# A change to a kernel

A Trainium2 kernel in Tile for eight cores. Each change is traced through the code before it is run; then its result is given, and at the end why.

## The inputs

From the reference program:

~~~python
kernel_name = 'mk_adj_preln_d2_adj_r2_c37f3e'
~~~

The reference program's inputs, by name, type and shape, before any split over the cores:

~~~text
x: bfloat16 [64, 128, 128]
adj: bfloat16 [128, 128]
L0_gnn_Wg0: bfloat16 [128, 128]
L0_gnn_bg0: bfloat16 [128]
L0_gnn_Wg1: bfloat16 [128, 128]
L0_gnn_bg1: bfloat16 [128]
L0_gnn_Wih: bfloat16 [4, 512, 128]
L0_gnn_Whh: bfloat16 [4, 512, 128]
L0_gnn_bih: bfloat16 [4, 512]
L0_gnn_bhh: bfloat16 [4, 512]
L1_gnn_W1: bfloat16 [256, 128]
L1_gnn_b1: bfloat16 [256]
L1_gnn_g1: bfloat16 [256]
L1_gnn_be1: bfloat16 [256]
L1_gnn_W2: bfloat16 [128, 256]
L1_gnn_b2: bfloat16 [128]
L1_gnn_g2: bfloat16 [128]
L1_gnn_be2: bfloat16 [128]
~~~

## The kernel

This version passes the check below. Parts that the changes do not touch are left out, as marked.

~~~python
from contextlib import ExitStack
from concourse import mybir, bass
from concourse.libnrt import (
    PhysicalAddress,
    get_dma_mask_from_physical,
    logical_to_physical_core_id,
)
BF = mybir.dt.bfloat16
F16 = mybir.dt.float16
F32 = mybir.dt.float32
I32 = mybir.dt.int32
AF = mybir.ActivationFunctionType
OP = mybir.AluOpType
ET = mybir.EngineType
NODE = 128
GROUPS = [list(range(8))]
EPS = 1e-5
RS_SEED, RS_A, RS_B = 1594953875.3161333, -2.25330519, 2.28251879
SLOT_GATE = (1, 0, 2, 3)
F_, I_, G_, O_ = range(4)
AHEAD = ("p", "q")
BON = (1500, 1200, 300, 0)
MIDB = 0
FXE = ("ACT",) * 4
XC_ENG = ("DVE", "POOL", "POOL", "POOL")
LN_SETS = ((0,), (1,), (2,), (3,))
WIN = 0
HOLD = 0.3
GAP = 0
def input_shard_spec():
    return {"x": (("core_a", "core_b", "hbm"), None, None)}
def _phys(node_id):
    return [logical_to_physical_core_id(k, node_id, trn_type="TRN2") for k in range(NODE)]
class Bank:
    def __init__(self, shy):
        self.shy, self.keep, self.slot, self.left, self.end = shy, False, None, 0, 0.0
    def __call__(self):
        return self.ap
class Op:
    pass
class Sched:
    LAT = {
# ... lines 43 to 45 left out
    def __init__(self):
        self.ops, self.writers, self.avail, self.banks = [], {}, {}, []
    def bank(self, shy=False):
        b = Bank(shy)
        self.banks.append(b)
        return b
    def op(self, eng, cost, fn, r=(), w=(), ps=(), bonus=0):
        o = Op()
        o.eng = eng if isinstance(eng, dict) else {eng: cost}
        o.fn, o.r, o.w, o.ps, o.bonus = fn, tuple(r), tuple(w), tuple(ps), bonus
        o.deps, o.users, o.ext = set(), [], 0.0
        for k in o.r:
            o.ext = max(o.ext, self.avail.get(k, 0.0))
            for d in self.writers.get(k, ()):
                o.deps.add(d)
        for b in o.ps:
            b.left += 1
        for d in o.deps:
            d.users.append(o)
        for k in o.w:
            self.writers.setdefault(k, []).append(o)
        o.idx = len(self.ops)
        self.ops.append(o)
        return o
    def lat(self, a, b):
        return self.LAT.get((a, b), 200 if a == "PE" else 160)
    def run(self, psum, t0=0.0):
        for o in reversed(self.ops):
            c = min(o.eng.values())
# ... lines 75 to 83 left out
        def place(b):
            opts = [i for i in range(8) if slots[i] is None]
            if b.shy and len(opts) < 3:
                return None
            return min(((freed[i], i) for i in opts), default=None)
# ... lines 89 to 135 left out
        for o in sorted(order, key=lambda o: (o.start, o.idx)):
            o.fn(o.on)
        self.makespan = max(free.values())
def kernel(tc, ins, outs):
    nc = tc.nc
    P = 128
    ins = {k: (v if isinstance(v, bass.AP) else v[tuple(slice(None) for _ in v.shape)]) for k, v in ins.items()}
    NG = 2
    GB = 4
    R = GB * P
    NS = 4
    SB = 2
    H = SB * P
    ENG = {"PE": nc.tensor, "ACT": nc.scalar, "DVE": nc.vector, "POOL": nc.gpsimd}
    with ExitStack() as es:
        const = es.enter_context(tc.tile_pool(name="const", bufs=1))
        psp = es.enter_context(tc.tile_pool(name="psp", bufs=1, space=bass.MemoryType.PSUM))
        psum = [psp.tile([P, 512], F32, name=f"ps{i}") for i in range(8)]
        count = [0]
        def T(shape, dt, name):
            count[0] += 1
            return const.tile(shape, dt, name=f"{name}_{count[0]}")
        xs = [T([P, GB, P], BF, "xs") for g in range(NG)]
        xsrc = ins["x"].rearrange("(g b) t d -> g t b d", g=NG)
        adj = T([P, P], BF, "adj")
        wg = [T([P, P], BF, "wg") for k in range(2)]
# ... lines 162 to 168 left out
        w2 = T([P, 2, P], BF, "w2")
        xp = [T([P, 4, P], BF, "xp") for g in range(NG)]
        wih_src = ins["L0_gnn_Wih"].rearrange("p (g m) h -> m p g h", g=4)
        whh_src = ins["L0_gnn_Whh"].rearrange("p (g m) h -> m p g h", g=4)
        for t in bg:
            nc.vector.memset(t[:], 0.0)
        nc.sync.dma_start(out=xs[0][:, 0:2], in_=xsrc[0][:, 0:2])
        nc.sync.dma_start(out=adj[:], in_=ins["adj"])
        nc.sync.dma_start(out=xs[0][:, 2:4], in_=xsrc[0][:, 2:4])
        nc.sync.dma_start(out=wg[0][:], in_=ins["L0_gnn_Wg0"])
        nc.sync.dma_start(out=bg[0][0:1, :], in_=ins["L0_gnn_bg0"].unsqueeze(0))
        nc.sync.dma_start(out=xs[1][:], in_=xsrc[1])
        nc.sync.dma_start(out=wg[1][:], in_=ins["L0_gnn_Wg1"])
        nc.sync.dma_start(out=bg[1][0:1, :], in_=ins["L0_gnn_bg1"].unsqueeze(0))
        nc.sync.dma_start(out=wih[:, 0], in_=wih_src[:, 0])
        nc.sync.dma_start(out=bihr[:], in_=ins["L0_gnn_bih"].rearrange("p (g m) -> (p g) m", g=4))
        nc.sync.dma_start(out=bhhr[:], in_=ins["L0_gnn_bhh"].rearrange("p (g m) -> (p g) m", g=4))
        for p in range(1, 4):
            nc.sync.dma_start(out=wih[:, p], in_=wih_src[:, p])
            nc.sync.dma_start(out=whh[:, p], in_=whh_src[:, p])
        nc.sync.dma_start(out=w1[:], in_=ins["L1_gnn_W1"].rearrange("(k c) d -> c k d", k=2))
        nc.sync.dma_start(out=w2[:], in_=ins["L1_gnn_W2"].rearrange("o (k c) -> o k c", k=2))
        nc.sync.dma_start(out=gbr[0:2], in_=ins["L1_gnn_g1"].rearrange("(k c) -> k c", k=2))
        nc.sync.dma_start(out=gbr[2:4], in_=ins["L1_gnn_be1"].rearrange("(k c) -> k c", k=2))
        nc.sync.dma_start(out=gbr[4:5], in_=ins["L1_gnn_g2"].unsqueeze(0))
        nc.sync.dma_start(out=gbr[5:6], in_=ins["L1_gnn_be2"].unsqueeze(0))
        for g in range(NG):
            nc.sync.dma_start(
                out=xp[g][:],
                in_=ins["x"].flatten().rearrange("(g p j d) -> g p j d", g=NG, p=P, j=4)[g],
            )
        S = Sched()
        S.avail = {
            "xs0": 2500, "adj": 2800, "xs1": 3100, "wg0": 3500, "bg0": 3800, "xs2": 4500, "xs3": 4500, "wg1": 4600, "bg1": 4900,
            "wih0": 5400, "bih": 5900, "wih1": 7000, "whh1": 7800, "wih2": 8600, "whh2": 9400,
            "wih3": 10200, "whh3": 11000, "w1": 11400, "w2": 11600, "gbr": 13000, "xp": 14500,
        }
        def mm(out, lhsT, rhs, start, stop):
            nc.tensor.matmul(out, lhsT=lhsT, rhs=rhs, start=start, stop=stop)
        def evac(e, out, in_, relu=False):
            if e == "ACT":
                nc.scalar.activation(out, in_, AF.Relu if relu else AF.Copy)
            elif relu:
                nc.vector.tensor_scalar(out, in_, 0.0, None, OP.max)
            else:
                nc.vector.tensor_copy(out, in_)
        def ev(n):
            return {"ACT": 51 + 0.833 * n, "DVE": 68 + 1.04 * n}
        def pe(n):
            return 0.5 * n + 5
        def dve(n, mode):
            return 64 + n * {1: 1.04, 2: 0.52, 4: 0.26}[mode]
        def rsqrt(S, key, out, v, n, bonus=0):
            y = T([P, n], F32, "rs_y")[:]
            t = T([P, n], F32, "rs_t")[:]
            u = T([P, n], F32, "rs_u")[:]
            q = T([P, n], F32, "rs_q")[:]
            V = nc.vector
            S.op("DVE", 71, lambda e: V.tensor_scalar(y.bitcast(I32), v.bitcast(I32), -0.5, RS_SEED, OP.mult, OP.add),
                 [key + "v"], [key + "y"], bonus=bonus)
            if n == 1:
                S.op("DVE", 73, lambda e: V.scalar_tensor_tensor(u, y, v, y, OP.mult, OP.mult),
                     [key + "y"], [key + "u"], bonus=bonus)
            else:
                S.op("DVE", 73, lambda e: V.tensor_tensor(t, y, y, OP.mult), [key + "y"], [key + "t"], bonus=bonus)
                S.op("DVE", 73, lambda e: V.tensor_tensor(u, t, v, OP.mult), [key + "t"], [key + "u"], bonus=bonus)
            S.op("DVE", 73, lambda e: V.scalar_tensor_tensor(q, u, RS_A, u, OP.add, OP.mult),
                 [key + "u"], [key + "q"], bonus=bonus)
            S.op("DVE", 73, lambda e: V.scalar_tensor_tensor(out, q, RS_B, y, OP.add, OP.mult),
                 [key + "q", key + "y"], [key + "o"], bonus=bonus)
        dummy = T([P, 1], F32, "dummy")
        warm = T([P, 512], BF, "warm")
        idf = T([P, P], F32, "idf")
        idb = T([P, P], BF, "idb")
        idb2 = T([P, P], BF, "idb2")
        idc = T([P, P], BF, "idc")
        ones = T([P, 1], BF, "ones")
        id4 = T([P, 4, P], BF, "id4")
        zg = T([P, 4, 8, 256], BF, "zg")
        msg1 = T([P, 2, 3], F32, "msg1")
        msg2 = T([P, 3], F32, "msg2")
        BIG = 1e6
        S.op("DVE", 60, lambda e: nc.vector.memset(dummy[:], 0.0), (), ["dummy"], bonus=BIG)
        S.op("ACT", 1400, lambda e: nc.scalar.activation(dummy[:], dummy[:], AF.Sigmoid), ["dummy"], (), bonus=BIG)
        S.op("DVE", 274, lambda e: nc.vector.memset(warm[:], 0.0), (), ["warm"], bonus=BIG)
        S.op("DVE", 10, lambda e: nc.vector.memset(ones[:], 1.0), (), ["ones"], bonus=BIG)
        S.op("POOL", 1100, lambda e: nc.gpsimd.memset(idf[:], 0.0), (), ["idf0"], bonus=BIG)
        S.op("POOL", 350, lambda e: nc.gpsimd.affine_select(
            out=idf[:], in_=idf[:], compare_op=OP.not_equal, fill=1.0, base=0,
            pattern=[[-1, P]], channel_multiplier=1), ["idf0"], ["idf"], bonus=BIG)
        S.op("DVE", 135, lambda e: nc.vector.tensor_copy(idb[:], idf[:]), ["idf"], ["idb"], bonus=BIG)
        S.op("DVE", 135, lambda e: nc.vector.tensor_scalar(idb2[:], idf[:], 2.0, None, OP.mult), ["idf"], ["idb2"])
        S.op("DVE", 135, lambda e: nc.vector.tensor_scalar(idc[:], idf[:], -1.0 / P, None, OP.add), ["idf"], ["idc"])
        wb = S.bank()
        wb2 = S.bank()
        def idle_mm(b, at):
            S.avail[f"t{at}"] = at
            S.op("PE", 132, lambda e: mm(b()[:, 0:256], warm[:, 0:P], warm[:, 0:256], True, True),
                 ["warm", f"t{at}"], (), [b], bonus=-1e6)
        for i in range(21):
            idle_mm(wb, 300 + 220 * i)
        for i in range(12):
            idle_mm(wb, 5000 + 330 * i)
        adjT = T([P, P], BF, "adjT")
        rs2 = T([P, 2, P], BF, "rs2")
        b1 = S.bank()
        S.op("PE", 107, lambda e: mm(b1()[:, 0:P], adj[:], idb[:], True, True), ["adj", "idb"], ["adjTp"], [b1], bonus=5000)
        S.op(ev(P), 0, lambda e: evac(e, adjT[:], b1()[:, 0:P]), ["adjTp"], ["adjT"], [b1], bonus=5000)
        S.op("DVE", 70, lambda e: nc.vector.memset(rs2[:], 0.0), (), ["rs2z"], bonus=BIG)
        b2 = S.bank()
        S.op("PE", 107, lambda e: mm(b2()[0:1, 0:P], ones[:], adjT[:], True, True), ["adjT", "ones"], ["rsp"], [b2])
        S.op("ACT", 270, lambda e: evac(e, rs2[0:1], b2()[0:1, 0:P].unsqueeze(1).to_broadcast([1, 2, P])),
             ["rsp", "rs2z"], ["rs2"], [b2])
        wT = {}
        def weights(p, src, w, early=False):
            t = T([P, 4, P], BF, f"wT{p}{src}")
            wT[p, src] = t
            b = S.bank()
            first = 1 if p == 0 else 0
            def tr(e):
                for s in range(first, 4):
                    mm(b()[:, s * P : (s + 1) * P], w[:, p, SLOT_GATE[s], :], (idb2 if s == G_ else idb)[:],
                       s == first, s == 3)
            def cp(e):
                evac(e, t[:, first:4, :].rearrange("p s m -> p (s m)"), b()[:, first * P :])
            n = (4 - first) * P
            S.op("PE", pe(n), tr, [f"w{src}h{p}" if src == "i" else f"whh{p}", "idb", "idb2"], [f"wTp{p}{src}"], [b])
            S.op(ev(n), 0, cp, [f"wTp{p}{src}"], [f"wT{p}{src}"], [b])
        biasT = T([P, 4, 4], F16, "biasT")
        gbT = T([P, 6], F32, "gbT")
        bb_ = S.bank()
        def bias_mm(e):
            mm(bb_()[:, 0:16], bihr[:], idb[0:16, 0:16], True, False)
            mm(bb_()[:, 0:16], bhhr[:], idb[0:16, 0:16], False, True)
        def bias_cp(e):
            v = bb_()[:, 0:16].rearrange("p (l g) -> p l g", g=4)
            nc.vector.tensor_copy(biasT[:, :, 1:4:2], v[:, :, 0:4:3])
            nc.vector.tensor_copy(biasT[:, :, 0], v[:, :, 1])
            nc.vector.tensor_scalar(biasT[:, :, 2], v[:, :, 2], 2.0, None, OP.mult)
        S.op("PE", 30, bias_mm, ["bih", "idb"], ["biasp"], [bb_])
        S.op("DVE", 215, bias_cp, ["biasp"], ["bias"], [bb_])
        gbb = S.bank()
        S.op("PE", 10, lambda e: mm(gbb()[:, 0:6], gbr[:], idb[0:6, 0:6], True, True), ["gbr", "idb"], ["gbp"], [gbb], bonus=-1e5)
        S.op("DVE", 71, lambda e: nc.vector.tensor_copy(gbT[:], gbb()[:, 0:6]), ["gbp"], ["gbT"], [gbb])
        xc = [T([P, GB, P], F16, "xc") for g in range(NG)]
        hT = [T([P, R], F16, "hT") for g in range(NG)]
        zT = [T([P, R], BF, "zT") for g in range(NG)]
        def bonus(s):
            return BON[s]
        def head_ln(ss):
            n = SB * len(ss)
            B = bonus(ss[0])
# ... lines 321 to 325 left out
            for i in range(n):
                s = ss[i // SB]
                x = xs[s // 2][:, 2 * (s % 2) + i % SB, :]
                S.op("DVE", 202, lambda e, i=i, x=x: nc.vector.bn_stats(st[:, i, :], x), [f"xs{s}"], [k + f"st{i}"], bonus=B)
                S.op("DVE", 75, lambda e, i=i: nc.vector.bn_aggr(mv[:, i, :], st[:, i, :]),
                     [k + f"st{i}"], [k + f"mv{i}"], bonus=B)
            S.op("DVE", 71, lambda e: nc.vector.tensor_scalar(ve[:], mv[:, :, 1], EPS, None, OP.add),
                 [k + f"mv{i}" for i in range(n)], [k + "v"], bonus=B)
            rsqrt(S, k, rstd[:], ve[:], n, bonus=B)
            for i in range(n):
# ... lines 336 to 338 left out
                c = xc[s // 2][:, 2 * (s % 2) + b, :]
                S.op(XC_ENG[s], {"DVE": 163, "POOL": 574}[XC_ENG[s]], lambda e, i=i, x=x, c=c: ENG[e].tensor_scalar(
                    c, x, mv[:, i, 0:1], None, OP.subtract), [k + f"mv{i}"], [f"xc{s}", f"xc{s}{b}"], bonus=B)
                def apply(e, i=i, s=s, b=b, c=c):
                    if e == "ACT":
                        nc.scalar.activation(h0[s][:, b, :], c, AF.Relu, scale=rstd[:, i : i + 1])
                    else:
                        nc.vector.tensor_scalar(h0[s][:, b, :], c, 0.0, rstd[:, i : i + 1], OP.max, OP.mult)
                S.op(H0_ENG[s], 0, apply, [f"xc{s}{b}", k + "o"], [f"h{s}_h0{b}"], bonus=B)
        h0 = [T([P, SB, P], BF, "h0") for s in range(NS)]
        H0_ENG = [{"DVE": 163, "ACT": 300}] * NS
        def head(s):
            B = bonus(s)
# ... lines 352 to 354 left out
            q = [S.bank() for i in range(4)]
            a1 = T([P, H], BF, "a1")
            z1 = T([P, SB, P], BF, "z1")
            u2 = T([P, SB, P], BF, "u2")
            for i in range(SB):
                S.op("PE", pe(P), lambda e, i=i: mm(q[0]()[:, blk[i]], h0[s][:, i, :], adjT[:], True, True),
                     [k + f"h0{i}", "adjT"], [k + "a"], [q[0]], bonus=B)
            S.op(ev(H), 0, lambda e: evac(e, a1[:], q[0]()[:, 0:H]), [k + "a"], [k + "b"], [q[0]], bonus=B)
# ... lines 363 to 368 left out
            def s3(e):
                for i in range(SB):
                    mm(q[2]()[:, blk[i]], z1[:, i, :], wg[1][:], i == 0, i == SB - 1)
# ... lines 372 to 376 left out
            def s4(e):
                for i in range(SB):
                    mm(q[3]()[:, blk[i]], u2[:, i, :], adjT[:], False, i == SB - 1)
# ... lines 380 to 383 left out
        def lstm_step(s, p, t, xin, n, hout, key, rk, wk):
            B = bonus(s)
# ... lines 386 to 390 left out
            def ps():
                return b().rearrange("p (s n) -> p s n", s=4)
            def pre0(e):
                mm(ps()[:, s0:4, 0:n], idb[:], biasT[:, pi, s0:4].unsqueeze(2).to_broadcast([P, m, n]), True, False)
            def pre1(e, j):
                mm(ps()[:, j, 0:n], wT[pi, "i"][:, j, :], xin, False, t == 0 and j == 3)
            def rec(e):
                for j in range(4):
                    mm(ps()[:, j, 0:n], wT[pi, "h"][:, j, :], hst[key, t - 1][:, 0:n], False, j == 3)
# ... lines 400 to 412 left out
            G = T([P, 4, n], F16, "G")
# ... lines 414 to 417 left out
            S.op("DVE", dve(n, 1), lambda e: nc.vector.scalar_tensor_tensor(
                ig[:], G[:, G_, :], -0.5, G[:, I_, :], OP.add, OP.mult), [k + "G"], [k + "ig"], bonus=B)
# ... lines 420 to 426 left out
                S.op("DVE", dve(n, 2), lambda e: nc.vector.tensor_tensor(c[:], fc[:], ig[:], OP.add),
                     [k + "fc", k + "ig"], [k + "c"], bonus=B)
# ... lines 429 to 437 left out
                S.op("DVE", dve(n, 2), lambda e: nc.vector.tensor_tensor(h[:], G[:, O_, :], th[:], OP.mult),
                     [k + "G", k + "th"], [k + "h"], bonus=B)
            else:
                def fin(e):
                    o, tt = G[:, O_, :], th[:]
                    if len(hout.shape) == 3:
                        o = o.rearrange("p (b w) -> p b w", b=hout.shape[1])
                        tt = tt.rearrange("p (b w) -> p b w", b=hout.shape[1])
                    nc.vector.tensor_tensor(hout, o, tt, OP.mult)
                S.op("DVE", dve(n, 2 if p == 1 else 1), fin, [k + "G", k + "th"], [wk], bonus=B)
        def lstm(s):
            g, b0 = s // 2, 2 * (s % 2)
            for i in range(SB):
                sl = slice((b0 + i) * P, (b0 + i + 1) * P)
                lstm_step(s, 1, 0, zT[g][:, sl], P, hT[g][:, sl], (s, 1, i), [f"zT{s}"], f"hT{s}_1")
            for p in range(2, 5):
                nw = P // p
                v = hT[g].rearrange("p (b t) -> p b t", b=GB)[:, b0 : b0 + SB, 0 : nw * p]
                v = v.rearrange("p b (w q) -> p b w q", q=p)
                for t in range(p):
                    lstm_step(s, p, t, v[:, :, :, t], SB * nw, v[:, :, :, p - 1] if t == p - 1 else None,
                              (s, p), [f"hT{s}_{p-1}"], f"hT{s}_{p}")
        AhT = T([P, P], BF, "AhT")
        w1T = T([P, 2, P], BF, "w1T")
        w2T = T([P, 2, P], BF, "w2T")
        def prep_layer1():
            V = nc.vector
            L = -1e5
            dg = T([P, P], BF, "dg")
            an = T([P, P], F32, "an")
            As = T([P, P], BF, "As")
            deg = T([P, 1], F32, "deg")
            dinv = T([P, 1], F32, "dinv")
            mones = T([P, 1], BF, "mones")
            b = S.bank()
            S.op("POOL", 40, lambda e: nc.gpsimd.memset(mones[:], -1.0), (), ["mones"], bonus=L)
            S.op("POOL", 400, lambda e: nc.gpsimd.tensor_tensor(dg[:], adj[:], idb[:], OP.mult), ["adj", "idb"], ["dg"], bonus=L)
            S.op("POOL", 400, lambda e: nc.gpsimd.tensor_tensor(an[:], adj[:], idf[:], OP.add), ["adj", "idf"], ["an"], bonus=L)
            def degree(e):
                mm(b()[:, 0:1], adj[:], ones[:], True, False)
                mm(b()[:, 0:1], adjT[:], ones[:], False, False)
                mm(b()[:, 0:1], dg[:], mones[:], False, True)
            S.op("PE", 30, degree, ["adj", "adjT", "ones", "dg", "mones"], ["csum"], [b], bonus=L)
            S.op("DVE", 70, lambda e: V.tensor_scalar(deg[:], b()[:, 0:1], 1.0, None, OP.add), ["csum"], ["degv"], [b], bonus=L)
            rsqrt(S, "deg", dinv[:], deg[:], 1, bonus=L)
            S.op("POOL", 400, lambda e: nc.gpsimd.tensor_scalar(As[:], an[:], dinv[:], float(P) ** 0.5, OP.mult, OP.mult),
                 ["an", "dego"], ["As"], bonus=L)
            b2 = S.bank()
            S.op("PE", 70, lambda e: mm(b2()[:, 0:P], As[:], idb[:], True, True), ["As", "idb"], ["AsT"], [b2], bonus=L)
            def scaled(e):
                if e == "ACT":
                    nc.scalar.activation(AhT[:], b2()[:, 0:P], AF.Copy, scale=dinv[:])
                else:
                    V.tensor_scalar(AhT[:], b2()[:, 0:P], dinv[:], None, OP.mult)
            S.op({"ACT": 251, "DVE": 258}, 0, scaled, ["AsT", "dego"], ["AhT"], [b2], bonus=L)
            for w, wt, nm in ((w1, w1T, "w1"), (w2, w2T, "w2")):
                b3 = S.bank()
                def tr(e, w=w, b3=b3):
                    for k in range(2):
                        mm(b3()[:, k * P : (k + 1) * P], w[:, k, :], idb[:], k == 0, k == 1)
                S.op("PE", 140, tr, [nm, "idb"], [nm + "p"], [b3], bonus=L)
                S.op(ev(H), 0, lambda e, wt=wt, b3=b3: evac(e, wt[:].rearrange("p k m -> p (k m)"), b3()[:, 0 : 2 * P]),
                     [nm + "p"], [nm + "T"], [b3], bonus=L)
        st1 = T([P, 2, NS, 6], F32, "st1")
        u1 = {(g, kk): S.bank() for g in range(NG) for kk in range(2)}
        us = [T([P, 2, R], F16, "us") for g in range(NG)]
        def mid(s):
            B = bonus(s) + MIDB
            g, b0 = s // 2, 2 * (s % 2)
            k = f"m{s}"
            V = nc.vector
            ss = T([P, SB], F32, "lc_ss")
            ve = T([P, SB], F32, "lc_ve")
            rstd = T([P, SB], F32, "lc_rstd")
            junk = T([P, SB, P], BF, "lc_junk")
            fx = T([P, SB, P], BF, "fx")
            ag = T([P, H], BF, "ag")
            q, q2 = S.bank(), S.bank()
            blk = [slice(i * P, (i + 1) * P) for i in range(SB)]
            S.op("PE", pe(H), lambda e: mm(q()[:, 0:H], idb[:], xc[g][:, b0 : b0 + SB, :], True, False),
                 [f"xc{s}", "idb", f"L{(s, 4)}3q"], [k + "x"], [q], bonus=B)
            def x2(e):
                for i in range(SB):
                    mm(q()[:, blk[i]], hT[g][:, (b0 + i) * P : (b0 + i + 1) * P], idc[:], False, i == SB - 1)
            S.op("PE", pe(H), x2, [f"hT{s}_4", "idc", k + "x"], [k + "y"], [q], bonus=B)
            for i in range(SB):
                S.op("ACT", 251, lambda e, i=i: nc.scalar.activation(
                    junk[:, i, :], q()[:, blk[i]], AF.Square, accum_out=ss[:, i : i + 1]), [k + "y"], [k + "ss"], [q], bonus=B)
            S.op("DVE", 73, lambda e: V.tensor_scalar(ve[:], ss[:], P * EPS, None, OP.add), [k + "ss"], [k + "v"], bonus=B)
            rsqrt(S, k, rstd[:], ve[:], SB, bonus=B)
            def apply(e):
                if e == "ACT":
                    for i in range(SB):
                        nc.scalar.activation(fx[:, i, :], q()[:, blk[i]], AF.Relu, scale=rstd[:, i : i + 1])
                else:
                    V.scalar_tensor_tensor(
                        fx[:], q()[:, 0:H].rearrange("p (b d) -> p b d", b=SB), 0.0,
                        rstd[:].unsqueeze(2).to_broadcast([P, SB, P]), OP.max, OP.mult)
            S.op({FXE[s]: {"ACT": 502, "DVE": 390}[FXE[s]]}, 0, apply, [k + "o", k + "y"], [k + "fx"], [q], bonus=B)
            def agg(e):
                for i in range(SB):
                    mm(q2()[:, blk[i]], fx[:, i, :], AhT[:], i == 0, i == SB - 1)
            S.op("PE", pe(H), agg, [k + "fx", "AhT"], [k + "g"], [q2], bonus=B)
            S.op(ev(H), 0, lambda e: evac(e, ag[:], q2()[:, 0:H]), [k + "g"], [k + "ag"], [q2], bonus=B)
            hs = slice(b0 * P, b0 * P + H)
            for kk in range(2):
                u = u1[g, kk]
                S.op("PE", pe(H), lambda e, kk=kk, u=u: mm(u()[:, hs], w1T[:, kk, :], ag[:], True, True),
                     [k + "ag", "w1T"] + ([f"m{s-1}u{kk}"] if s % 2 else []), [k + f"u{kk}"], [u], bonus=B)
            for kk in range(2):
                u = u1[g, kk]
                S.op("DVE", 332, lambda e, kk=kk, u=u: V.bn_stats(st1[:, kk, s, :], u()[:, hs]),
                     [k + f"u{kk}"], [f"st1_{s}" if s == 0 else "st1", k + f"st{kk}"], [u], bonus=B)
                S.op(ev(H), 0, lambda e, kk=kk, u=u: evac(e, us[g][:, kk, hs], u()[:, hs]),
                     [k + f"st{kk}"], (), [u], bonus=-3e5)
        def eps1():
            S.op("DVE", 70, lambda e: nc.vector.tensor_scalar(
                st1[:, :, 0, 2], st1[:, :, 0, 2], NG * R * EPS, None, OP.add), ["st1_0"], ["st1"], bonus=-1e5)
        weights(0, "i", wih, early=True)
        for ss in LN_SETS:
            head_ln(ss)
        for s in range(NS):
            head(s)
        for p in range(1, 4):
            weights(p, "i", wih)
            weights(p, "h", whh)
        for s in range(NS):
            lstm(s)
        prep_layer1()
        for s in range(NS):
            mid(s)
        for i in range(4):
            for r in range(0, 8, 2):
                S.op("POOL", 400, lambda e, i=i, r=r: nc.gpsimd.memset(zg[:, i, r : r + 2, :].bitcast(F32), 0.0), (), (), bonus=-2e5)
        S.op("POOL", 550, lambda e: nc.gpsimd.tensor_copy(id4[:], idb[:].unsqueeze(1).to_broadcast([P, 4, P])),
             ["idb"], ["id4"], bonus=-2e5)
        S.op("POOL", 40, lambda e: nc.gpsimd.memset(msg1[:], 1.0), (), ["msg1i"])
        S.op("POOL", 40, lambda e: nc.gpsimd.memset(msg2[:], 1.0), (), ["msg2i"])
        eps1()
        for i in range(24):
            idle_mm(wb2, 38000 + 300 * i)
        for kk in range(2):
            S.op("DVE", 75, lambda e, kk=kk: nc.vector.bn_aggr(msg1[:, kk, 1:3], st1[:, kk].rearrange("p g s -> p (g s)")),
                 ["st1", "msg1i"], ["msg1"])
        with tc.manual_schedule(engines={ET.PE, ET.Activation, ET.DVE, ET.Pool}):
            S.run(psum)
        print("phase 1 estimate", S.makespan)
        yps, zps = psum[0:2], psum[2:6]
        def idle(n, out):
            for i in range(n):
                mm(out[:, 0:256], warm[:, 0:P], warm[:, 0:256], True, True)
        gat1 = T([P, 8, 2, 3], F32, "gat1")
        with tc.collective(replica_groups=GROUPS, shared_outs=[gat1[:]], sems=2) as cc:
            inc = cc.remote_dma_broadcast_einops(
                gat1[:], msg1[:], remote_sem=cc.sems[0], local_sem=cc.sems[1], repeat="R p h f -> S p R h f"
            )
            cc.wait_inc(cc.sems[0], inc, acquire=[gat1[:]])
            cc.wait_inc(cc.sems[1], nc.gpsimd.remote_dma_broadcast_local_sem_inc, acquire_for_writing=[msg1[:]],
                        block_collective=True)
        def rsqrt_times(out, v, y, g, n):
            u, q, yg = T([P, n], F32, "ru"), T([P, n], F32, "rq"), T([P, n], F32, "ryg")
            V = nc.vector
            V.tensor_scalar(y.bitcast(I32), v.bitcast(I32), -0.5, RS_SEED, OP.mult, OP.add)
            for k in range(n):
                V.scalar_tensor_tensor(u[:, k : k + 1], y[:, k : k + 1], v[:, k : k + 1], y[:, k : k + 1], OP.mult, OP.mult)
            V.tensor_tensor(yg[:], y, g, OP.mult)
            V.scalar_tensor_tensor(q[:], u[:], RS_A, u[:], OP.add, OP.mult)
            V.scalar_tensor_tensor(out, q[:], RS_B, yg[:], OP.add, OP.mult)
        mv1 = T([P, 2, 2], F32, "mv1")
        a1 = T([P, 2], F32, "a1c")
        pb1 = T([P, 2], F32, "pb1")
        y1 = T([P, 2], F32, "y1")
        h1 = [T([P, 2, R], BF, "h1") for g in range(NG)]
        y16 = [T([P, R], F16, "y16") for g in range(NG)]
        st2 = T([P, NG, 6], F32, "st2")
        beB = T([P, P], F32, "beB")
        ORDER = {ET.PE, ET.Activation, ET.DVE}
        with tc.manual_schedule(engines=ORDER):
            V = nc.vector
            idle(16, yps[0])
            V.tensor_copy(beB[:], gbT[:, 5:6].to_broadcast([P, P]))
            for k in range(2):
                V.bn_aggr(mv1[:, k, :], gat1[:, :, k, :])
            rsqrt_times(a1[:], mv1[:, :, 1], y1[:], gbT[:, 0:2], 2)
            for k in range(2):
                V.scalar_tensor_tensor(
                    pb1[:, k : k + 1], a1[:, k : k + 1], mv1[:, k, 0:1], gbT[:, 2 + k : 3 + k], OP.mult, OP.subtract)
            for g in range(NG):
                for k in range(2):
                    V.tensor_scalar(h1[g][:, k, :], us[g][:, k, :], a1[:, k : k + 1], pb1[:, k : k + 1], OP.mult, OP.max)
            for g in range(NG):
                for k in range(2):
                    mm(yps[g][:], w2T[:, k, :], h1[g][:, k, :], k == 0, k == 1)
            for g in range(NG):
                V.bn_stats(st2[:, g, :], yps[g][:])
                if g == 0:
                    V.tensor_scalar(st2[:, 0, 2:3], st2[:, 0, 2:3], NG * R * EPS, None, OP.add)
                nc.scalar.activation(y16[g][:], yps[g][:], AF.Copy)
            V.bn_aggr(msg2[:, 1:3], st2[:].rearrange("p g s -> p (g s)"))
        gat2 = T([P, 8, 3], F32, "gat2")
        with tc.collective(replica_groups=GROUPS, shared_outs=[gat2[:]], sems=2) as cc:
            inc = cc.remote_dma_broadcast_einops(
                gat2[:], msg2[:], remote_sem=cc.sems[0], local_sem=cc.sems[1], repeat="R p f -> S p R f"
            )
            cc.wait_inc(cc.sems[0], inc, acquire=[gat2[:]])
            cc.wait_inc(cc.sems[1], nc.gpsimd.remote_dma_broadcast_local_sem_inc, acquire_for_writing=[msg2[:]],
                        block_collective=True)
        mv2 = T([P, 2], F32, "mv2")
        a2 = T([P, 1], F32, "a2")
        y2 = T([P, 1], F32, "y2")
        mB = T([P, P], F32, "mB")
        bb = T([P, P], BF, "bb")
        diag = T([P, P], F16, "diag")
        z = [T([P, 2, P], BF, "z") for i in range(4)]
        with tc.manual_schedule(engines=ORDER):
            for i in range(4):
                g, j0 = i // 2, 2 * (i % 2)
                mm(zps[i][:, 0:H], idb[:], xp[g][:, j0 : j0 + 2, :], True, False)
                for j in range(2):
                    mm(zps[i][:, j * P : (j + 1) * P], hT[g][:, j0 + j : R : 4], idb[:], False, False)
            idle(6, yps[1])
            V.bn_aggr(mv2[:], gat2[:].rearrange("p r f -> p (r f)"))
            rsqrt_times(a2[:], mv2[:, 1:2], y2[:], gbT[:, 4:5], 1)
            V.tensor_copy(mB[:], mv2[:, 0:1].to_broadcast([P, P]))
            V.tensor_scalar(diag[:], idb[:], a2[:], None, OP.mult)
            V.scalar_tensor_tensor(bb[:], mB[:], a2[:], beB[:], OP.mult, OP.subtract, reverse1=True)
            for i in range(4):
                g, j0 = i // 2, 2 * (i % 2)
                for j in range(2):
                    mm(zps[i][:, j * P : (j + 1) * P], y16[g][:, j0 + j : R : 4], diag[:], False, False)
                mm(zps[i][:, 0:H], bb[:], id4[:, 0:2, :], False, True)
                evac("ACT" if i % 2 == 0 else "DVE", z[i][:], zps[i][:, 0:H].rearrange("p (j d) -> p j d", j=2))
        out_v = outs[0][:, :, :].flatten().rearrange("(r g p h f) -> g h p r f", r=8, g=NG, p=P, h=2)
        for i in range(4):
            nc.sync.dma_start(out=out_v[i // 2, i % 2][:, 0, :], in_=z[i][:].rearrange("p j d -> p (j d)"))
        same = _phys(0) == _phys(1)
        with tc.collective(replica_groups=GROUPS, shared_outs=[zg[:]], sems=4) as cc:
            for arm in tc.SwitchCoreId([ET.Pool], n=NODE if same else 4 * NODE):
                phys = _phys(arm.node_id_4 & 1)
                me = phys.index(arm.pa.phys)
                rank, root = me % 8, phys[me - me % 8]
                if rank:
                    pa = PhysicalAddress.from_phys(root)
                    for i in range(4):
                        cc.remote_dma(
                            zg[:, i, rank, :], z[i][:].rearrange("p j d -> p (j d)"), remote_sem=cc.sems[i], pid=pa.pnc,
                            routing_id=pa.rid, dma_engine_mask=get_dma_mask_from_physical(arm.pa.phys, root),
                        )
                else:
                    cc.wait_entry_barrier(synchronizes=[zg[:]])
            for arm in tc.SwitchCoreId([ET.Pool], n=NODE if same else 4 * NODE):
                phys = _phys(arm.node_id_4 & 1)
                me = phys.index(arm.pa.phys)
                if me % 8 == 0:
                    total = sum(
                        get_dma_mask_from_physical(phys[me + k], arm.pa.phys).bit_count() for k in range(1, 8)
                    )
                    for i in range(4):
                        cc.wait_inc(cc.sems[i], total, acquire=[zg[:, i]])
        for i in range(4):
            nc.sync.dma_start(out=out_v[i // 2, i % 2][:, 1:8, :], in_=zg[:, i, 1:8, :])
~~~

## The check

Each version is built for the chip and then run in the instruction-level simulator with its race detector on. The run must end, and the outputs must be finite and agree with the reference within bounds. A version can fail by a data race, a semaphore race, a deadlock, NaN or inf, wrong values, a read of memory that it has not written, or a refusal by the build. The simulator fills memory that was never written with NaN and refuses most reads of bytes that still belong to an earlier tile. Tile gives a tile its slot at its first write; tiles of one tag take their slots in the order in which the code first writes them, while other ready work may be reordered; a deadlock over slots is found when the kernel is built. The race detector takes semaphore waits and drains, with what follows from them, as order. Queue order serves between TensorE's matmuls and transposes, except in the row-tile case below; on another engine it does not order a compute instruction's write after an earlier compute instruction's read, whatever the distance. It also counts as data races, when nothing orders them, two engines on one PSUM bank and 32-partition quadrant, reads included; two matmuls from different row tiles of one tiling mode into one bank and quadrant; and two Pool instructions in which different Q7 cores both read or both write the same 16 partitions, the cores being counted from each operand's start partition. A wait on an engine's compute instruction covers its earlier compute instructions. Most reads of SBUF or PSUM bytes last written under another tensor's name are refused, padding included.

## Change 1, to the kernel above

~~~diff
--- before.py
+++ after.py
@@ -244,7 +244,10 @@
         idc = T([P, P], BF, "idc")
         ones = T([P, 1], BF, "ones")
         id4 = T([P, 4, P], BF, "id4")
-        zg = T([P, 4, 8, 256], BF, "zg")
+        zg1 = T([P, 8, 256], BF, "zg1")
+        zg2 = T([P, 8, 512], BF, "zg2")
+        xg = T([P, 8, 256], F16, "xg")
+        yg = T([P, 8, 256], F16, "yg")
         msg1 = T([P, 2, 3], F32, "msg1")
         msg2 = T([P, 3], F32, "msg2")
         BIG = 1e6
@@ -566,9 +569,10 @@
         prep_layer1()
         for s in range(NS):
             mid(s)
-        for i in range(4):
-            for r in range(0, 8, 2):
-                S.op("POOL", 400, lambda e, i=i, r=r: nc.gpsimd.memset(zg[:, i, r : r + 2, :].bitcast(F32), 0.0), (), (), bonus=-2e5)
+        for t in (xg, yg, zg1, zg2):
+            for r in range(0, 8, 1 if t is zg2 else 2):
+                S.op("POOL", 400, lambda e, t=t, r=r: nc.gpsimd.memset(
+                    t[:, r : r + (1 if t is zg2 else 2), :].bitcast(F32), 0.0), (), (), bonus=-2e5)
         S.op("POOL", 550, lambda e: nc.gpsimd.tensor_copy(id4[:], idb[:].unsqueeze(1).to_broadcast([P, 4, P])),
              ["idb"], ["id4"], bonus=-2e5)
         S.op("POOL", 40, lambda e: nc.gpsimd.memset(msg1[:], 1.0), (), ["msg1i"])
@@ -582,10 +586,17 @@
         with tc.manual_schedule(engines={ET.PE, ET.Activation, ET.DVE, ET.Pool}):
             S.run(psum)
         print("phase 1 estimate", S.makespan)
-        yps, zps = psum[0:2], psum[2:6]
+        yps, zps, eps_, xps = psum[0:2], psum[2:4], psum[4:8], psum[6]
+        ORDER = {ET.PE, ET.Activation, ET.DVE}
         def idle(n, out):
             for i in range(n):
                 mm(out[:, 0:256], warm[:, 0:P], warm[:, 0:256], True, True)
+        def arms():
+            same = _phys(0) == _phys(1)
+            for arm in tc.SwitchCoreId([ET.Pool], n=NODE if same else 4 * NODE):
+                phys = _phys(arm.node_id_4 & 1)
+                me = phys.index(arm.pa.phys)
+                yield arm, phys[me - me % 8 : me - me % 8 + 8], me % 8
         gat1 = T([P, 8, 2, 3], F32, "gat1")
         with tc.collective(replica_groups=GROUPS, shared_outs=[gat1[:]], sems=2) as cc:
             inc = cc.remote_dma_broadcast_einops(
@@ -595,104 +606,132 @@
             cc.wait_inc(cc.sems[1], nc.gpsimd.remote_dma_broadcast_local_sem_inc, acquire_for_writing=[msg1[:]],
                         block_collective=True)
         def rsqrt_times(out, v, y, g, n):
-            u, q, yg = T([P, n], F32, "ru"), T([P, n], F32, "rq"), T([P, n], F32, "ryg")
+            u, q, yg_ = T([P, n], F32, "ru"), T([P, n], F32, "rq"), T([P, n], F32, "ryg")
             V = nc.vector
             V.tensor_scalar(y.bitcast(I32), v.bitcast(I32), -0.5, RS_SEED, OP.mult, OP.add)
             for k in range(n):
                 V.scalar_tensor_tensor(u[:, k : k + 1], y[:, k : k + 1], v[:, k : k + 1], y[:, k : k + 1], OP.mult, OP.mult)
-            V.tensor_tensor(yg[:], y, g, OP.mult)
+            V.tensor_tensor(yg_[:], y, g, OP.mult)
             V.scalar_tensor_tensor(q[:], u[:], RS_A, u[:], OP.add, OP.mult)
-            V.scalar_tensor_tensor(out, q[:], RS_B, yg[:], OP.add, OP.mult)
+            V.scalar_tensor_tensor(out, q[:], RS_B, yg_[:], OP.add, OP.mult)
         mv1 = T([P, 2, 2], F32, "mv1")
         a1 = T([P, 2], F32, "a1c")
-        pb1 = T([P, 2], F32, "pb1")
+        pb1 = [T([P, 1], F32, "pb1") for k in range(2)]
         y1 = T([P, 2], F32, "y1")
         h1 = [T([P, 2, R], BF, "h1") for g in range(NG)]
-        y16 = [T([P, R], F16, "y16") for g in range(NG)]
         st2 = T([P, NG, 6], F32, "st2")
-        beB = T([P, P], F32, "beB")
-        ORDER = {ET.PE, ET.Activation, ET.DVE}
+        beB = T([P, P], BF, "beB")
+        ng2 = T([P, 1], F32, "ng2")
+        xq = T([P, 256], F16, "xq")
+        yq = T([P, 2, P], F16, "yq")
+        def rows(out, g, j0, nj, last):
+            mm(out, idb[:], xp[g][:, j0 : j0 + nj, :], True, False)
+            for j in range(nj):
+                mm(out[:, j * P : (j + 1) * P], hT[g][:, j0 + j : R : 4], idb[:], False, False)
+            mm(out, beB[:], id4[:, 0:nj, :], False, last)
         with tc.manual_schedule(engines=ORDER):
             V = nc.vector
-            idle(16, yps[0])
             V.tensor_copy(beB[:], gbT[:, 5:6].to_broadcast([P, P]))
+            V.tensor_scalar(ng2[:], gbT[:, 4:5], -1.0, None, OP.mult)
+            rows(xps[:, 0:256], 0, 0, 2, True)
+            nc.scalar.activation(xq[:], xps[:, 0:256], AF.Copy)
+            for g in range(NG):
+                rows(zps[g][:], g, 0, 4, False)
+            idle(8, yps[0])
             for k in range(2):
                 V.bn_aggr(mv1[:, k, :], gat1[:, :, k, :])
             rsqrt_times(a1[:], mv1[:, :, 1], y1[:], gbT[:, 0:2], 2)
             for k in range(2):
                 V.scalar_tensor_tensor(
-                    pb1[:, k : k + 1], a1[:, k : k + 1], mv1[:, k, 0:1], gbT[:, 2 + k : 3 + k], OP.mult, OP.subtract)
+                    pb1[k][:], a1[:, k : k + 1], mv1[:, k, 0:1], gbT[:, 2 + k : 3 + k], OP.mult, OP.subtract)
             for g in range(NG):
                 for k in range(2):
-                    V.tensor_scalar(h1[g][:, k, :], us[g][:, k, :], a1[:, k : k + 1], pb1[:, k : k + 1], OP.mult, OP.max)
+                    V.tensor_scalar(h1[g][:, k, :], us[g][:, k, :], a1[:, k : k + 1], pb1[k][:], OP.mult, OP.max)
             for g in range(NG):
                 for k in range(2):
                     mm(yps[g][:], w2T[:, k, :], h1[g][:, k, :], k == 0, k == 1)
-            for g in range(NG):
-                V.bn_stats(st2[:, g, :], yps[g][:])
-                if g == 0:
-                    V.tensor_scalar(st2[:, 0, 2:3], st2[:, 0, 2:3], NG * R * EPS, None, OP.add)
-                nc.scalar.activation(y16[g][:], yps[g][:], AF.Copy)
+            V.bn_stats(st2[:, 0, :], yps[0][:])
+            nc.scalar.activation(yq[:], yps[0][:].rearrange("p (q j) -> p j q", j=4)[:, 0:2, :], AF.Copy)
+            V.tensor_scalar(st2[:, 0, 2:3], st2[:, 0, 2:3], NG * R * EPS, None, OP.add)
+            V.bn_stats(st2[:, 1, :], yps[1][:])
             V.bn_aggr(msg2[:, 1:3], st2[:].rearrange("p g s -> p (g s)"))
         gat2 = T([P, 8, 3], F32, "gat2")
-        with tc.collective(replica_groups=GROUPS, shared_outs=[gat2[:]], sems=2) as cc:
+        mv2 = T([P, 2], F32, "mv2")
+        na2 = T([P, 1], F32, "na2")
+        y2 = T([P, 1], F32, "y2")
+        diag = T([P, P], F16, "diag")
+        yc = [T([P, 4, P], F16, "yc") for g in range(NG)]
+        z = [T([P, 4, P], BF, "z") for g in range(NG)]
+        PART = ((1, 5), (5, 8))
+        yx = [T([P, b - a, 2, P], F16, "yx") for a, b in PART]
+        zx = [T([P, b - a, 2, P], BF, "zx") for a, b in PART]
+        with tc.collective(replica_groups=GROUPS, shared_outs=[gat2[:], xg[:], yg[:], zg1[:], zg2[:]], sems=6) as cc:
+            s_gat, s_loc, s_x, s_y, s_z1, s_z2 = cc.sems
+            def send(arm, chip, dst, src, sem):
+                pa = PhysicalAddress.from_phys(chip[0])
+                cc.remote_dma(dst, src, remote_sem=sem, pid=pa.pnc, routing_id=pa.rid,
+                              dma_engine_mask=get_dma_mask_from_physical(arm.pa.phys, chip[0]))
+            def total(chip):
+                return sum(get_dma_mask_from_physical(c, chip[0]).bit_count() for c in chip[1:])
+            for arm, chip, rank in arms():
+                if rank:
+                    send(arm, chip, xg[:, rank, :], xq[:], s_x)
+                    send(arm, chip, yg[:, rank, :], yq[:].rearrange("p j q -> p (j q)"), s_y)
+                else:
+                    cc.wait_entry_barrier(synchronizes=[xg[:], yg[:], zg1[:], zg2[:]])
+                    cc.wait_inc(s_x, total(chip), acquire=[xg[:]])
+                    cc.wait_inc(s_y, total(chip), acquire=[yg[:]])
             inc = cc.remote_dma_broadcast_einops(
-                gat2[:], msg2[:], remote_sem=cc.sems[0], local_sem=cc.sems[1], repeat="R p f -> S p R f"
+                gat2[:], msg2[:], remote_sem=s_gat, local_sem=s_loc, repeat="R p f -> S p R f"
             )
-            cc.wait_inc(cc.sems[0], inc, acquire=[gat2[:]])
-            cc.wait_inc(cc.sems[1], nc.gpsimd.remote_dma_broadcast_local_sem_inc, acquire_for_writing=[msg2[:]],
+            cc.wait_inc(s_gat, inc, acquire=[gat2[:]])
+            cc.wait_inc(s_loc, nc.gpsimd.remote_dma_broadcast_local_sem_inc, acquire_for_writing=[msg2[:]],
                         block_collective=True)
-        mv2 = T([P, 2], F32, "mv2")
-        a2 = T([P, 1], F32, "a2")
-        y2 = T([P, 1], F32, "y2")
-        mB = T([P, P], F32, "mB")
-        bb = T([P, P], BF, "bb")
-        diag = T([P, P], F16, "diag")
-        z = [T([P, 2, P], BF, "z") for i in range(4)]
-        with tc.manual_schedule(engines=ORDER):
-            for i in range(4):
-                g, j0 = i // 2, 2 * (i % 2)
-                mm(zps[i][:, 0:H], idb[:], xp[g][:, j0 : j0 + 2, :], True, False)
-                for j in range(2):
-                    mm(zps[i][:, j * P : (j + 1) * P], hT[g][:, j0 + j : R : 4], idb[:], False, False)
-            idle(6, yps[1])
-            V.bn_aggr(mv2[:], gat2[:].rearrange("p r f -> p (r f)"))
-            rsqrt_times(a2[:], mv2[:, 1:2], y2[:], gbT[:, 4:5], 1)
-            V.tensor_copy(mB[:], mv2[:, 0:1].to_broadcast([P, P]))
-            V.tensor_scalar(diag[:], idb[:], a2[:], None, OP.mult)
-            V.scalar_tensor_tensor(bb[:], mB[:], a2[:], beB[:], OP.mult, OP.subtract, reverse1=True)
-            for i in range(4):
-                g, j0 = i // 2, 2 * (i % 2)
-                for j in range(2):
-                    mm(zps[i][:, j * P : (j + 1) * P], y16[g][:, j0 + j : R : 4], diag[:], False, False)
-                mm(zps[i][:, 0:H], bb[:], id4[:, 0:2, :], False, True)
-                evac("ACT" if i % 2 == 0 else "DVE", z[i][:], zps[i][:, 0:H].rearrange("p (j d) -> p j d", j=2))
-        out_v = outs[0][:, :, :].flatten().rearrange("(r g p h f) -> g h p r f", r=8, g=NG, p=P, h=2)
-        for i in range(4):
-            nc.sync.dma_start(out=out_v[i // 2, i % 2][:, 0, :], in_=z[i][:].rearrange("p j d -> p (j d)"))
-        same = _phys(0) == _phys(1)
-        with tc.collective(replica_groups=GROUPS, shared_outs=[zg[:]], sems=4) as cc:
-            for arm in tc.SwitchCoreId([ET.Pool], n=NODE if same else 4 * NODE):
-                phys = _phys(arm.node_id_4 & 1)
-                me = phys.index(arm.pa.phys)
-                rank, root = me % 8, phys[me - me % 8]
+            with tc.manual_schedule(engines=ORDER):
+                for i in range(4):
+                    n = 512 if i < 3 else 256
+                    mm(eps_[i][:, 0:n], idb[:], xg[:, 1 + 2 * i : min(3 + 2 * i, 8), :], True, False)
+                idle(14, yps[0])
+                V.bn_aggr(mv2[:], gat2[:].rearrange("p r f -> p (r f)"))
+                for g in range(NG):
+                    nc.scalar.activation(yc[g][:], yps[g][:].rearrange("p (q j) -> p j q", j=4), AF.Identity,
+                                         bias=mv2[:, 0:1], scale=-1.0)
+                rsqrt_times(na2[:], mv2[:, 1:2], y2[:], ng2[:], 1)
+                V.tensor_scalar(diag[:], idb[:], na2[:], None, OP.mult)
+                def center(i):
+                    a, b = PART[i]
+                    V.tensor_scalar(yx[i][:].rearrange("p r j q -> p (r j q)"), yg[:, a:b, :].rearrange("p r f -> p (r f)"),
+                                    mv2[:, 0:1], -1.0, OP.subtract, OP.mult)
+                for g in range(NG):
+                    for j in range(4):
+                        mm(zps[g][:, j * P : (j + 1) * P], yc[g][:, j, :], diag[:], False, j == 3)
+                for r in range(1, 8):
+                    i = 0 if r < 5 else 1
+                    e, c = eps_[(r - 1) // 2], (r - 1) % 2
+                    for j in range(2):
+                        mm(e[:, (2 * c + j) * P : (2 * c + j + 1) * P], yx[i][:, r - PART[i][0], j, :], diag[:], False,
+                           j == 1 and (c == 1 or r == 7))
+                def out_x(e, b, i, a, n):
+                    evac(e, zx[i][:, a : a + n], eps_[b][:, 0 : n * 256].rearrange("p (r j d) -> p r j d", r=n, j=2))
+                center(0)
+                evac("ACT", z[0][:], zps[0][:].rearrange("p (j d) -> p j d", j=4))
+                evac("DVE", z[1][:], zps[1][:].rearrange("p (j d) -> p j d", j=4))
+                center(1)
+                out_x("ACT", 0, 0, 0, 2)
+                out_x("DVE", 1, 0, 2, 2)
+                out_x("ACT", 2, 1, 0, 2)
+                out_x("DVE", 3, 1, 2, 1)
+            out_g = outs[0][:, :, :].flatten().rearrange("(r g p f) -> g p r f", r=8, g=NG, p=P)
+            for g in range(NG):
+                nc.sync.dma_start(out=out_g[g][:, 0, :], in_=z[g][:].rearrange("p j d -> p (j d)"))
+            for i, (a, b) in enumerate(PART):
+                nc.sync.dma_start(out=out_g[0][:, a:b, 0:256], in_=zx[i][:].rearrange("p r j d -> p r (j d)"))
+            for arm, chip, rank in arms():
                 if rank:
-                    pa = PhysicalAddress.from_phys(root)
-                    for i in range(4):
-                        cc.remote_dma(
-                            zg[:, i, rank, :], z[i][:].rearrange("p j d -> p (j d)"), remote_sem=cc.sems[i], pid=pa.pnc,
-                            routing_id=pa.rid, dma_engine_mask=get_dma_mask_from_physical(arm.pa.phys, root),
-                        )
+                    send(arm, chip, zg1[:, rank, :], z[0][:, 2:4, :].rearrange("p j d -> p (j d)"), s_z1)
+                    send(arm, chip, zg2[:, rank, :], z[1][:].rearrange("p j d -> p (j d)"), s_z2)
                 else:
-                    cc.wait_entry_barrier(synchronizes=[zg[:]])
-            for arm in tc.SwitchCoreId([ET.Pool], n=NODE if same else 4 * NODE):
-                phys = _phys(arm.node_id_4 & 1)
-                me = phys.index(arm.pa.phys)
-                if me % 8 == 0:
-                    total = sum(
-                        get_dma_mask_from_physical(phys[me + k], arm.pa.phys).bit_count() for k in range(1, 8)
-                    )
-                    for i in range(4):
-                        cc.wait_inc(cc.sems[i], total, acquire=[zg[:, i]])
-        for i in range(4):
-            nc.sync.dma_start(out=out_v[i // 2, i % 2][:, 1:8, :], in_=zg[:, i, 1:8, :])
+                    cc.wait_inc(s_z1, total(chip), acquire=[zg1[:]])
+                    cc.wait_inc(s_z2, total(chip), acquire=[zg2[:]])
+        nc.sync.dma_start(out=out_g[0][:, 1:8, 256:512], in_=zg1[:, 1:8, :])
+        nc.sync.dma_start(out=out_g[1][:, 1:8, :], in_=zg2[:, 1:8, :])
~~~

### Trace

1. Hunks in diff order.
   - `zg` becomes `zg1` [P,8,256] BF, `zg2` [P,8,512] BF, plus `xg` and `yg` [P,8,256] F16.
   - The Pool memsets now run over these four tiles.
   - PSUM names change: `yps` is psum[0:2], `zps` psum[2:4], `eps_` psum[4:8], `xps` psum[6], the same tile as `eps_[2]`.
   - `arms()` yields the core arm, chip and rank.
   - `rsqrt_times` renames a local; `pb1` becomes two [P,1] tiles; `y16` and `mB` go; `beB` becomes BF; `ng2`, `xq`, `yq` and `rows` arrive.
   - Phase 2 computes `xq`, opens `zps[0..1]` early, sends through `yq`, and leaves y in `yps`.
   - The second collective has six semaphores and takes in the sends of x and y, the `gat2` broadcast, the final schedule, the stores and the z sends.
   - The last two stores read `zg1` and `zg2`.

2. Memsets. For `xg`, `yg` and `zg1`, r is 0, 2, 4, 6 with two rows of 256 two-byte elements, viewed as [P,2,128] F32. For `zg2`, r is 0 to 7 with one row of 512, viewed as [P,1,256] F32. Every row 0 to 7 of all four is written, under its own name. Later reads of `xg[:, 1:8]` and `yg[:, 1:8]` on nonzero ranks therefore find zeros, not unwritten bytes.

3. Bank 6 is used twice. `rows(xps[:, 0:256], 0, 0, 2, True)` writes columns 0 to 255, and ACT copies them into `xq`. Later `mm(eps_[2][:, 0:512], ...)` starts a new group with start True. Does the second write meet the first read? Both go through the one tile psum[6], so the write-after-read dependency is visible to the dependency tracking, and the start clears the bank's bits. The first group ended with `last` True. Nothing is lost here.

4. `rows` algebra. The first matmul starts the bank over nj·128 columns, nj transposes of `hT` accumulate, and `beB` against `id4[:, 0:nj, :]` gives out[q, j·128+d] = be2[d]. For g = 0 and 1 with nj = 4 this is 512 columns, exactly one bank, left open in psum[2] and psum[3]. No other group touches those banks before the closing matmuls, so the Trainium skill's warning in "PSUM — Partial Sum Buffer" about two open groups in one bank and quadrant is not met.

5. Signs. `ng2` is -g2, so `na2` is -a2 and `diag` is -a2 on the diagonal. `yc` is mean - y, from `AF.Identity` with scale -1.0 and bias `mv2[:, 0:1]`. The product is (y - mean)·a2. `center` gives (yg - mean)·(-1), the same form. With be2 already added, the sum matches the old `bb` form.

6. Does `yps[0]` still hold y when `yc[0]` reads it? In phase 2 the w2 matmuls fill `yps[0]`; `bn_stats` and `yq` read it. The old `y16` copies are gone, so columns 0 to 511 of y for g = 0 now live only in psum[0]. In the last schedule the order is: the four `eps_` matmuls, then `idle(14, yps[0])`, then `nc.scalar.activation(yc[g][:], yps[g][:]...)`. Each idle call is `mm(out[:, 0:256], warm[:, 0:P], warm[:, 0:256], True, True)`. `warm` was set to 0.0, so columns 0 to 255 of psum[0] become zero before ACT reads them.

7. Consequence of step 6. With t = 4q + j, columns 0 to 255 are q = 0 to 63 for all four j. `yc[0][:, j, 0:64]` becomes mean - 0, so output rows q below 64 of `z[0]` get -mean·a2 in place of (y - mean)·a2. The old code idled on `yps[1]` after `y16` had been taken, which was harmless; here it is not. These are finite wrong values of the order of a normalised activation, on every schedule that follows the dependencies.

8. Is `yx` written before it is read? `center` is only defined ahead of the loops: `def center(i):` with its `V.tensor_scalar(yx[i]...` inside. The loop `for r in range(1, 8):` then issues `mm(e[...], yx[i][:, r - PART[i][0], j, :], diag[:], ...)`.
   - r = 1: i = 0, `eps_[0]`, c = 0, j = 0 and 1, reads `yx[0][:, 0]`.
   - r = 4: i = 0, `eps_[1]`, c = 1, reads `yx[0][:, 3]`.
   - r = 7: i = 1, `eps_[3]`, c = 0, reads `yx[1][:, 2]`.

   All fourteen matmuls are issued in the code before `center(0)` and `center(1)` are called, which stand below `def out_x`.

9. Could the intended engine order rescue step 8? `manual_schedule` fixes the order on PE, ACT and DVE, and dependencies come from the access history in the order the code traces. A read traced before any write has no producer to wait on; the later `center(0)` becomes a write after that read. No other line writes `yx`: its tiles are made by `T(...)` with fresh names, no memset covers them (the memset list is `xg, yg, zg1, zg2`), and no DMA lands there. So `diag` is multiplied with bytes nobody has written; each tile even lacks a slot then, since a slot comes at the first write.

10. Which form does that take? The reads are by TensorE, of F16 tiles with unique tags and no earlier owner under that name. Either the read before the first write is refused, or NaN is read and would pass through `eps_` into `zx`. The read precedes the NaN in any output, so a read of unwritten memory is met first.

11. Remaining places. Nonzero ranks send `xq` and `yq`; the root waits `total(chip)` on `s_x` and `s_y`, each on its own semaphore, seven senders each. `s_z1` and `s_z2` likewise. Every core broadcasts `msg2` after its arm, and no cycle shows. `zx` slices: `out_x(.., 0, 0, 0, 2)`, `(1, 0, 2, 2)`, `(2, 1, 0, 2)`, `(3, 1, 2, 1)` cover 4 and 3 rows. Store shapes agree: `out_g[0][:, a:b, 0:256]` against (j d) = 256. Closing flags: stop is at c = 1 or r = 7 with j = 1, the last matmul of each bank.

12. Weighing. Two faults are certain on the printed order: `idle(14, yps[0])` overwriting half of y in psum[0] (wrong values, seen only when outputs are compared), and fourteen matmuls reading `yx` ahead of its only writer. The second stops the build or the simulator at the read, before any comparison. The forecast is a read of never-written memory, with NaN or a build refusal as the less likely labels for the same lines.

Verdict before the run: it reads memory that it has not written, or goes out of bounds (chance of passing: 3 in 100).

### Result

The version read memory that it had not written, or went out of bounds.

~~~text
concourse.bass_interp.WorkerFailure: Worker process crashed during simulation: 1 (exit code 1), 2 (exit code 1), 3 (exit code 1), 4 (exit code 1), 5 (exit code 1), 6 (exit code 1), 8 (exit code 1)
Worker 1 raised RuntimeError: Attempt to read data for sbuf tensor yx_381_1453 (id: 385) accessed memory that's uninitialized
(The other workers' errors are in this exception's `raised`, and on stderr.)
~~~

## Trying a fix

Step 8: `yx_381_1453`, refused on worker 1, is a `yx` tile read by the closing matmuls ahead of `center`. Both `center` calls must be traced before them. Step 6's `idle(14, yps[0])` is mended too: it idles in `eps_[3]` before that bank's own start.

~~~diff
--- before.py
+++ after.py
@@ -691,6 +691,7 @@
                 for i in range(4):
                     n = 512 if i < 3 else 256
+                    if i == 3:
+                        idle(14, eps_[3])
                     mm(eps_[i][:, 0:n], idb[:], xg[:, 1 + 2 * i : min(3 + 2 * i, 8), :], True, False)
-                idle(14, yps[0])
                 V.bn_aggr(mv2[:], gat2[:].rearrange("p r f -> p (r f)"))
                 for g in range(NG):
@@ -703,4 +704,6 @@
                     V.tensor_scalar(yx[i][:].rearrange("p r j q -> p (r j q)"), yg[:, a:b, :].rearrange("p r f -> p (r f)"),
                                     mv2[:, 0:1], -1.0, OP.subtract, OP.mult)
+                center(0)
+                center(1)
                 for g in range(NG):
                     for j in range(4):
@@ -714,8 +717,6 @@
                 def out_x(e, b, i, a, n):
                     evac(e, zx[i][:, a : a + n], eps_[b][:, 0 : n * 256].rearrange("p (r j d) -> p r j d", r=n, j=2))
-                center(0)
                 evac("ACT", z[0][:], zps[0][:].rearrange("p (j d) -> p j d", j=4))
                 evac("DVE", z[1][:], zps[1][:].rearrange("p (j d) -> p j d", j=4))
-                center(1)
                 out_x("ACT", 0, 0, 0, 2)
                 out_x("DVE", 1, 0, 2, 2)
~~~

Both `yx` tiles are now written before the fourteen matmuls, and the idle matmuls end before `eps_[3]` is started over its 256 columns, so y in `psum[0]` survives. No tile or semaphore count changes, and the engine orders form no cycle. What remains is a fault hidden so far: a race around the new sends, or rounding of the float16 copies. Neither shows in the printed lines, so a pass is likelier. Chance of passing: 77 in 100.

The patched version passed the check.

The run confirms that the patch cures the refused read; it was not run on a chip. Moving the idle matmuls was not tested alone. "Both `center` calls must be traced before them" asks too much: `center(1)` has to precede only the matmuls from r = 5 to 7. A call between r = 4 and r = 5 would also serve; like the patch, it would stand ahead of the DVE copy into `z[1]` unless that copy were moved too.

## Why change 1 failed

The deciding rule is the check's: a matmul's read of bytes never written is refused. Tile takes dependencies from the order in which the code issues the accesses, and a `def` issues nothing. Before the change the closing matmuls read `y16`, which the schedule block before them had written.

A chip would be harmed as well (not run). By the code, the fourteen matmuls would take whatever bytes the slot held.

The trace in hindsight. Step 8 decided it, and its recount stands.

Step 11 is false in "the root waits `total(chip)` on `s_x` and `s_y`": these `cc.wait_inc` calls lack `block_collective`, so they only declare the counts, and later accesses of `xg` and `yg` wait. Its "likewise" for `s_z1` and `s_z2` is false in the same way.

Step 10 left refusal or NaN open; the result shows the read refused, during simulation.

Step 6 is false in saying that y for g = 0 lives only in psum[0]: `yq` keeps its columns with j = 0 and 1. `yc[0]` still reads psum[0], so the second fault, steps 6 and 7, holds by the code, though no run showed it. The patched version lacks it: `idle(14, eps_[3])` writes that bank before its starting matmul, which overwrites the same 256 columns.

To carry over. When a change wraps a tile's only write in a local function, find each call and check that it stands before the first traced read; the place of the `def` orders nothing.
